# A change to a kernel

A Trainium2 kernel in Tile for eight cores. Each change is traced through the code before it is run; then its result is given, and at the end why.

## The inputs

From the reference program:

~~~python
kernel_name = 'mk_early_fusion_d1_tok_img1024_r4_2694e1'
~~~

The reference program's inputs, by name, type and shape, before any split over the cores:

~~~text
x: bfloat16 [8, 128, 128, 3]
txt: bfloat16 [8, 128, 256]
L0_tok_W: bfloat16 [768, 256]
L0_attn_Wq: bfloat16 [256, 256]
L0_attn_gq: bfloat16 [256]
L0_attn_bq: bfloat16 [256]
L0_attn_Wk: bfloat16 [256, 256]
L0_attn_gk: bfloat16 [256]
L0_attn_bk: bfloat16 [256]
L0_attn_Wv: bfloat16 [256, 256]
L0_attn_gv: bfloat16 [256]
L0_attn_bv: bfloat16 [256]
L0_attn_Wp: bfloat16 [256, 256]
L0_attn_bp: bfloat16 [256]
L0_ffn_W_fc: bfloat16 [1024, 256]
L0_ffn_ln_w: bfloat16 [1024]
L0_ffn_ln_b: bfloat16 [1024]
L0_ffn_W_proj: bfloat16 [256, 1024]
~~~

## The kernel

This version passes the check below.

~~~python
import contextlib
from concourse import mybir, masks
from concourse.replica_groups import (
    PhysicalAddress,
    get_dma_mask_from_physical,
    logical_to_physical_core_id,
)
BF = mybir.dt.bfloat16
F32 = mybir.dt.float32
ALU = mybir.AluOpType
ACT = mybir.ActivationFunctionType
AX = mybir.AxisListType
ET = mybir.EngineType
B = ("core_a", "core_b", "hbm")
NH = 1024
P = 96
def input_shard_spec():
    return {
        "x": (B, None, None, None),
        "txt": (B, None, None),
        "L0_ffn_W_fc": (B, None),
        "L0_ffn_W_proj": (None, B),
        "L0_ffn_ln_w": (B,),
        "L0_ffn_ln_b": (B,),
    }
def rank_address(arm, r):
    phys = logical_to_physical_core_id(arm.logical - arm.logical % 8 + r, arm.node_id_4)
    return PhysicalAddress.from_phys(phys, node_id=arm.node_id_4)
def kernel(tc, ins, outs):
    nc = tc.nc
    out = outs[0]
    V, S, G, T, SP = nc.vector, nc.scalar, nc.gpsimd, nc.tensor, nc.sync
    with contextlib.ExitStack() as es:
        sb = es.enter_context(tc.sbuf_pool(name="sb", bufs=1))
        tp = es.enter_context(tc.psum_pool(name="tp", bufs=2))
        mm = es.enter_context(tc.psum_pool(name="mm", bufs=2))
        big = es.enter_context(tc.psum_pool(name="big", bufs=3))
        st = es.enter_context(tc.psum_pool(name="st", bufs=1))
        es.enter_context(tc.manual_schedule(engines={ET.PE, ET.Activation, ET.DVE, ET.Pool, ET.SP}))
        x_sb = sb.tile([128, 512], BF, name="x_sb")
        wt = sb.tile([112, 8, 256], BF, name="wt")
        hA = sb.tile([P, 256], BF, name="hA")
        hB = sb.tile([P, 256], BF, name="hB")
        wn = sb.tile([128, 4, 2, 256], BF, name="wn")
        wfc = sb.tile([128, 256], BF, name="wfc")
        wpj = sb.tile([128, 2, 128], BF, name="wpj")
        vl = sb.tile([32, 128], BF, name="vl")
        vb = sb.tile([32, 128], BF, name="vb")
        bp = sb.tile([P, 256], BF, name="bp")
        junk = sb.tile([128, 256], BF, name="junk")
        eps = sb.tile([128, 1], F32, name="eps")
        V.memset(junk[:], 0.0)
        V.memset(eps[:], 1e-5)
        scr = sb.tile([128, 1], F32, name="scr")
        S.activation(scr[:], eps[:], ACT.Abs_reciprocal_sqrt)
        V.memset(x_sb[:, 0:64], 0.0)
        V.memset(x_sb[:, 448:512], 0.0)
        V.memset(wt[0:16], 0.0)
        V.memset(vl[:], 0.0)
        V.memset(vb[:], 0.0)
        SP.dma_start(out=x_sb[:, 64:448], in_=ins["x"][0].rearrange("p w c -> p (w c)"))
        SP.dma_start(out=wt[16:112], in_=ins["L0_tok_W"].rearrange("(g p) h -> p g h", g=8))
        SP.dma_start(out=hB[:], in_=ins["txt"][0, 32:128])
        SP.dma_start(out=hA[64:96], in_=ins["txt"][0, 0:32])
        SP.dma_start(out=wfc[:], in_=ins["L0_ffn_W_fc"][:, :])
        SP.dma_start(out=wpj[:], in_=ins["L0_ffn_W_proj"].rearrange("(k p) h -> p k h", p=128))
        for i, n in enumerate("qkv"):
            SP.dma_start(out=wn[:, i], in_=ins["L0_attn_W" + n].rearrange("(k p) d -> p k d", p=128))
        SP.dma_start(out=wn[:, 3], in_=ins["L0_attn_Wp"].rearrange("(k p) d -> p k d", p=128))
        SP.dma_start(out=bp[:], in_=ins["L0_attn_bp"].rearrange("(o d) -> o d", o=1).broadcast_to([P, 256]))
        for i, n in enumerate(("ffn_ln_w", "ffn_ln_b")):
            SP.dma_start(out=vl[i:i + 1], in_=ins["L0_" + n].rearrange("(k p) -> k p", p=128))
        for i, n in enumerate(("gq", "gk", "gv", "bq", "bk", "bv")):
            SP.dma_start(out=vb[2 * i:2 * i + 2], in_=ins["L0_attn_" + n].rearrange("(k p) -> k p", p=128))
        ident = sb.tile([128, 128], BF, name="ident")
        masks.make_identity(nc, ident[:])
        stt = st.tile([128, 512], F32, name="st")
        def warm(n):
            for _ in range(n):
                T.matmul(stt[:, 256:512], junk[:, 0:128], junk[:], start=True, stop=True)
        perm = sb.tile([128, 2, 8, 8], BF, name="perm")
        V.tensor_copy(perm[:], ident[:].rearrange("p (i g t) -> p t g i", g=8, t=2))
        xT = sb.tile([128, 9 * 64], BF, name="xT")
        V.memset(xT[:, 512:576], 0.0)
        ones_f = sb.tile([128, 128], F32, name="ones_f")
        V.memset(ones_f[:], 1.0)
        ones_b = sb.tile([128, 1], BF, name="ones_b")
        V.memset(ones_b[:], 1.0)
        flo = sb.tile([128, 1], F32, name="flo")
        V.memset(flo[:], 0.5e-6 / 8)
        mhalf = sb.tile([128, 6], F32, name="mhalf")
        V.memset(mhalf[:], -0.5)
        gs = sb.tile([128, 8, 2], F32, name="gs")
        bsv = sb.tile([128, 8, 6], F32, name="bsv")
        bs = sb.tile([128, 8, 8], F32, name="bs")
        wg = sb.tile([128, 8, 518], BF, name="wg")
        fg = [sb.tile([P, 7, 256], BF, name="fg%d" % c) for c in range(2)]
        cc_es = contextlib.ExitStack()
        cc = cc_es.enter_context(tc.collective(
            replica_groups=[list(range(8))],
            shared_outs=[gs[:], bsv[:], bs[:], wg[:], fg[0][:], fg[1][:]], sems=7))
        g = sb.tile([128, 8, 2, P + 1], BF, name="g")
        G.memset(g[:, :, :, P:P + 1], 1.0)
        qT = sb.tile([128, 518], BF, name="qT")
        G.memset(qT[:, 512:518], 1.0)
        bmask = sb.tile([128, 2, 128], BF, name="bmask")
        G.memset(bmask[:], 0.25)
        bm3 = bmask[:].rearrange("p a (j e) -> p a j e", e=16)
        G.affine_select(out=bm3, in_=bm3, pattern=[[0, 2], [-16, 8], [0, 16]], compare_op=ALU.is_ge, fill=0.0,
                        base=0, channel_multiplier=1)
        G.affine_select(out=bm3, in_=bm3, pattern=[[0, 2], [16, 8], [0, 16]], compare_op=ALU.is_ge, fill=0.0,
                        base=15, channel_multiplier=-1)
        xnT = sb.tile([128, 2, 2 * P], BF, name="xnT")
        s6 = sb.tile([P, 4, 6], F32, name="s6")
        mv = sb.tile([P, 4, 2], F32, name="mv")
        rs = sb.tile([P, 4], F32, name="rs")
        xn = sb.tile([P, 4, 256], BF, name="xn")
        def ln_rstd(i):
            S.activation(rs[:, i:i + 1], mv[:, i, 1:2], ACT.Abs_reciprocal_sqrt, bias=eps[:P])
        def ln_apply(src, i):
            V.tensor_scalar(xn[:, i], src, mv[:, i, 0:1], rs[:, i:i + 1], op0=ALU.subtract, op1=ALU.mult)
        def ln_T(p, i):
            for k in range(2):
                T.transpose(p[:, k], xn[:, i, k * 128:(k + 1) * 128], ident[:P, :P])
        warm(9)
        for t in range(2):
            p = tp.tile([128, 8, 64], F32, name="tp")
            pv = p[:].rearrange("c g (i j) -> c g i j", j=8)
            for j in range(8):
                c0 = 64 + 48 * j - (16, 64)[t]
                T.matmul(pv[:, :, :, j], x_sb[:, c0:c0 + 128], perm[:, t], start=True, stop=True)
            sl = slice(64 * t, 64 * t + 64)
            for h in range(2):
                (V.tensor_copy if t == 0 else S.copy)(
                    xT[sl, 256 * h:256 * h + 256], p[sl, 4 * h:4 * h + 4].rearrange("c g k -> c (g k)"))
        warm(3)
        hp = mm.tile([P, 256], F32, name="mm")
        for gi in range(8):
            T.matmul(hp[:], xT[0:112, gi * 64:gi * 64 + P], wt[:, gi], start=(gi == 0), stop=(gi == 7))
        V.bn_stats(s6[:, 1], hB[:])
        V.bn_aggr(mv[:, 1], s6[:, 1])
        ln_rstd(1)
        ln_apply(hB[:], 1)
        V.bn_stats(s6[64:96, 0], hA[64:96])
        pB = mm.tile([128, 2, P], BF, name="mm")
        ln_T(pB, 1)
        gl = sb.tile([128, 2], F32, name="gl")
        ab = sb.tile([128, 256], BF, name="ab")
        S.activation(ab[:], wfc[:], ACT.Abs, accum_out=gl[:, 0:1])
        S.activation(ab[:], wpj[:].rearrange("p k h -> p (k h)"), ACT.Abs, accum_out=gl[:, 1:2])
        cc.remote_dma_broadcast_einops(gs[:], gl[:], remote_sem=cc.sems[0], repeat="R p f -> S p R f")
        cc.wait_inc(cc.sems[0], 16, acquire=[gs[:]])
        wT = sb.tile([128, 4, 2, 256], BF, name="wT")
        def w_T(w, pool, name, copy):
            p = pool.tile([128, 2, 256], BF, name=name)
            for k in range(2):
                for eb in range(2):
                    T.transpose(p[:, k, eb * 128:(eb + 1) * 128],
                                wn[:, w, eb, k * 128:(k + 1) * 128], ident[:])
            return lambda: copy(wT[:, w], p[:])
        ev_q = w_T(0, tp, "tp", S.copy)
        ev_k = w_T(1, tp, "tp", S.copy)
        ev_v = w_T(2, big, "big", V.tensor_copy)
        qkv = [None] * 3
        for w in (2, 0, 1):
            qkv[w] = big.tile([128, 2, 2 * P], F32, name="big")
        bst = sb.tile([128, 4, 6], F32, name="bst")
        bl = sb.tile([128, 8], F32, name="bl")
        blv = sb.tile([128, 6], F32, name="blv")
        V.memset(blv[:], 0.0)
        def qkv_mm(w, eb, c):
            for k in range(2):
                T.matmul(qkv[w][:, eb, c * P:(c + 1) * P], wT[:, w, k, eb * 128:(eb + 1) * 128],
                         xnT[:, k, c * P:(c + 1) * P], start=(k == 0), stop=(k == 1))
        V.bn_stats(s6[0:64, 0], hp[0:64])
        V.bn_aggr(mv[:, 0], s6[:, 0])
        S.copy(hA[0:64], hp[0:64])
        ln_rstd(0)
        ev_q()
        V.tensor_copy(xnT[:, :, P:2 * P], pB[:])
        ln_apply(hA[:], 0)
        ev_v()
        pA = mm.tile([128, 2, P], BF, name="mm")
        T.matmul(stt[:, 0:16], ones_f[:], gs[:].rearrange("p r f -> p (r f)"), start=True, stop=True)
        ln_T(pA, 0)
        ev_p = w_T(3, tp, "tp", S.copy)
        V.tensor_copy(xnT[:, :, 0:P], pA[:])
        th = sb.tile([128, 2, 8], F32, name="th")
        tpos = sb.tile([128, 2], F32, name="tpos")
        for i in range(2):
            S.activation(th[:, i], stt[:, 0:16].rearrange("p (r f) -> p f r", f=2)[:, i], ACT.Identity,
                         scale=0.5 / (256 * NH), bias=flo[:], accum_out=tpos[:, i:i + 1])
        ev_k()
        ev_p()
        for w, c in ((2, 1), (0, 1), (2, 0), (0, 0), (1, 1), (1, 0)):
            for eb in range(2):
                qkv_mm(w, eb, c)
        qn = sb.tile([128, 2, 256], BF, name="qn")
        qb = sb.tile([128, 2, 256], BF, name="qb")
        ws = (wfc[:], wpj[:].rearrange("p k h -> p (k h)"))
        qa = sb.tile([128, 256], BF, name="qa")
        def q_lo(i):
            V.tensor_scalar(qb[:, i], ws[i], -1.0, tpos[:, i:i + 1], op0=ALU.mult, op1=ALU.is_gt)
        q_lo(0)
        V.tensor_scalar(qa[:], ws[0], tpos[:, 0:1], None, op0=ALU.is_gt)
        q_lo(1)
        G.tensor_sub(qn[:, 0], qa[:], qb[:, 0])
        sq = sb.tile([128, 4, 2 * P], BF, name="sq")
        e2 = sb.tile([128, 2], F32, name="e2")
        bl3 = bl[:].rearrange("p (j t) -> p j t", t=2)
        for eb in range(2):
            S.activation(sq[:, 2 * eb], qkv[1][:, eb], ACT.Identity, scale=1.0 / 192, accum_out=bl3[:, 2 + eb, 0:1])
            S.activation(sq[:, 2 * eb + 1], qkv[1][:, eb], ACT.Square, scale=192.0 ** -0.5,
                         accum_out=bl3[:, 2 + eb, 1:2])
        for eb in range(2):
            V.bn_stats(bst[:, eb], qkv[2][:, eb])
        for eb in range(2):
            V.bn_aggr(blv[:, 3 * eb:3 * eb + 2], bst[:, eb])
        cc.remote_dma_broadcast_einops(bsv[:], blv[:], remote_sem=cc.sems[6], repeat="R p f -> S p R f")
        cc.wait_inc(cc.sems[6], 16, acquire=[bsv[:]])
        for eb in range(2):
            V.bn_stats(bst[:, 2 + eb], qkv[0][:, eb])
        for eb in range(2):
            V.bn_aggr(bl3[:, eb], bst[:, 2 + eb])
        V.tensor_mul(e2[:], bl3[:, 0:2, 0], bl3[:, 0:2, 0])
        V.tensor_add(bl3[:, 0:2, 1], bl3[:, 0:2, 1], e2[:])
        cc.remote_dma_broadcast_einops(bs[:], bl[:], remote_sem=cc.sems[1], repeat="R p f -> S p R f")
        cc.wait_inc(cc.sems[1], 16, acquire=[bs[:]])
        qp = [tp.tile([128, 2, 128], BF, name="tp")]
        def q_T(i):
            for k in range(2):
                T.transpose(qp[i][:, k], qn[:, i, k * 128:(k + 1) * 128], ident[:])
        q_T(0)
        S.copy(qT[:, 0:256], qp[0][:].rearrange("p a b -> p (a b)"))
        py = []
        def residual(h):
            py.append(mm.tile([P, 256], F32, name="mm"))
            T.matmul(py[-1][:], ident[:P, :P], h[:], start=True, stop=False)
            T.matmul(py[-1][:], ident[:P, :P], bp[:], start=False, stop=False)
        residual(hA)
        vp = mm.tile([128, 2, 32], BF, name="mm")
        for i, t in enumerate((vl, vb)):
            T.transpose(vp[:, i], t[:], ident[:32, :32])
        lnv = sb.tile([128, 1], F32, name="lnv")
        lnvb = sb.tile([128, 2], BF, name="lnvb")
        gm = sb.tile([128, 2, 6], F32, name="gm")
        b4 = sb.tile([128, 6], F32, name="b4")
        S.activation(b4[:], vp[:, 1, 6:12], ACT.Copy, scale=4.0, bias=-4.0)
        S.mul(gm[:, 0], vp[:, 1, 0:6], 4.0 * 8 ** 0.5)
        S.mul(lnv[:], vp[:, 0, 0:1], NH ** 0.5)
        S.mul(lnvb[:, 0:1], vp[:, 0, 0:1], NH ** 0.5)
        S.copy(lnvb[:, 1:2], vp[:, 0, 1:2])
        S.activation(scr[:], eps[:], ACT.Sigmoid)
        qp.append(tp.tile([128, 2, 128], BF, name="tp"))
        bsum = sb.tile([128, 2, 6], F32, name="bsum")
        bv = sb.tile([128, 6], F32, name="bv")
        br = sb.tile([128, 6], F32, name="br")
        sc = sb.tile([128, 2, 6], F32, name="sc")
        bi = sb.tile([128, 6], F32, name="bi")
        v_, qk_ = slice(4, 6), slice(0, 4)
        def var(js, step):
            if step == 0:
                V.scalar_tensor_tensor(bv[:, js], bsum[:, 0, js], 1.0 / 8, bsum[:, 0, js], op0=ALU.mult, op1=ALU.mult)
            elif step == 1:
                V.tensor_sub(bv[:, js], bsum[:, 1, js], bv[:, js])
            else:
                V.tensor_scalar(bv[:, js], bv[:, js], 0.0, 8e-5, op0=ALU.max, op1=ALU.add)
        def bpow(js):
            G.tensor_tensor(br[:, js], bv[:, js], mhalf[:, 0:2], op=ALU.pow)
        def gmean(js):
            V.scalar_tensor_tensor(gm[:, 1, js], bsum[:, 0, js], 1.0 / 8, gm[:, 0, js], op0=ALU.mult, op1=ALU.mult)
        def coef_s(js, n=2):
            V.tensor_mul(sc[:, :, js], gm[:, :, js], br[:, js].unsqueeze(1).broadcast_to([128, 2, n]))
        def coef_b(js):
            V.tensor_sub(bi[:, js], b4[:, js], sc[:, 1, js])
        qpT = sb.tile([128, 256], BF, name="qpT")
        pub = stt[:, 80:84]
        qps = qp[1][:].rearrange("p a b -> p (a b)")
        bv3 = bsv[:].rearrange("p r (e t) -> p r e t", t=3)
        V.tensor_mul(bv3[:, :, :, 2], bv3[:, :, :, 0], bv3[:, :, :, 0])
        V.tensor_reduce(bsum[:, 0, v_], bv3[:, :, :, 0].rearrange("p r e -> p e r"), axis=AX.X, op=ALU.add)
        V.tensor_reduce(bsum[:, 1, v_], bv3[:, :, :, 1:3].rearrange("p r e t -> p e r t"), axis=AX.XY, op=ALU.add)
        for step in range(3):
            var(v_, step)
        bpow(v_)
        V.scalar_tensor_tensor(qn[:, 1], ws[1], tpos[:, 1:2], qb[:, 1], op0=ALU.is_gt, op1=ALU.subtract)
        warm(8)
        q_T(1)
        residual(hB)
        V.tensor_reduce(bsum[:, :, qk_], bs[:].rearrange("p r (j t) -> p t j r", t=2), axis=AX.X, op=ALU.add)
        var(qk_, 0)
        gmean(v_)
        var(qk_, 1)
        coef_s(v_)
        var(qk_, 2)
        for eb in range(2):
            bpow(slice(eb, 4, 2))
        coef_b(v_)
        V.tensor_copy(qpT[:], qps)
        V.tensor_scalar(qT[:, 256:512], qps, lnv[:], None, op0=ALU.mult)
        gmean(qk_)
        for k in range(2):
            T.matmul(pub[:, 2 * k:2 * k + 2], qpT[:, k * 128:(k + 1) * 128], lnvb[:], start=True, stop=True)
        V.tensor_copy(qT[:, 513:517], pub[:])
        cc.remote_dma_broadcast_einops(wg[:], qT[:], remote_sem=cc.sems[2], repeat="R p f -> S p R f")
        cc.wait_inc(cc.sems[2], 16, acquire=[wg[:]])
        coef_s(slice(0, 4, 2))
        coef_b(slice(0, 4, 2))
        vT = sb.tile([128, 2, 2 * P], BF, name="vT")
        qs = sb.tile([128, 2, 2 * P], BF, name="qs")
        ks = sb.tile([128, 2, 2 * P], BF, name="ks")
        vs = sb.tile([P, 2, 2, 128], BF, name="vs")
        vv = sb.tile([128, 2, 128], BF, name="vv")
        M = sb.tile([128, 2, 256], BF, name="M")
        qk = sb.tile([128, 2, 2 * P], BF, name="qk")
        def sig(d, w, eb):
            j = 2 * w + eb
            S.activation(d[:, eb], qkv[w][:, eb], ACT.Sigmoid, bias=bi[:, j:j + 1], scale=sc[:, 0, j:j + 1])
        pt = [tp.tile([P, 2, 128], BF, name="tp") for _ in range(2)]
        pm = []
        for eb in range(2):
            sig(vT, 2, eb)
            for c in range(2):
                T.transpose(pt[eb][:, c], vT[:, eb, c * P:(c + 1) * P], ident[:])
            V.tensor_copy(vs[:, eb], pt[eb][:])
            if eb == 0:
                coef_s(slice(1, 4, 2))
            else:
                coef_b(slice(1, 4, 2))
        for eb in range(2):
            sig(qs, 0, eb)
            sig(ks, 1, eb)
        pvv = (stt[:, 0:128], big.tile([128, 128], F32, name="big")[:])
        for eb in range(2):
            for c in range(2):
                T.matmul(pvv[eb], vs[:, eb, c], vs[:, eb, c], start=(c == 0), stop=(c == 1))
            V.tensor_mul(vv[:, eb], pvv[eb], bmask[:, eb])
        V.tensor_mul(qk[:, 0], qs[:, 0], ks[:, 0])
        for eb in range(2):
            pm.append(tp.tile([128, 256], F32, name="tp"))
            T.matmul(pm[eb][:], vv[:, eb], wT[:, 3, eb], start=True, stop=True)
        V.tensor_copy(M[:, 0], pm[0][:])
        V.tensor_mul(qk[:, 1], qs[:, 1], ks[:, 1])
        S.copy(M[:, 1], pm[1][:])
        for c in range(2):
            for eb in range(2):
                T.matmul(py[c][:], qk[:, eb, c * P:(c + 1) * P], M[:, eb], start=False, stop=(eb == 1))
        x2T = sb.tile([128, 2, 2 * P], BF, name="x2T")
        ubf = sb.tile([128, 4], F32, name="ubf")
        ubc = sb.tile([128, 4], BF, name="ubc")
        V.bn_stats(s6[:, 2], py[0][:])
        V.bn_aggr(mv[:, 2], s6[:, 2])
        ln_rstd(2)
        V.bn_stats(s6[:, 3], py[1][:])
        V.bn_aggr(mv[:, 3], s6[:, 3])
        ln_rstd(3)
        S.activation(scr[:], eps[:], ACT.Gelu)
        warm(7)
        ln_apply(py[0][:], 2)
        V.tensor_reduce(ubf[:], wg[:, :, 513:517].rearrange("p r f -> p f r"), axis=AX.X, op=ALU.add)
        G.tensor_copy(ubc[:], ubf[:])
        seen = sb.tile([128, 4], F32, name="seen")
        for i, t in enumerate((gs, bsv, bs, wg)):
            G.tensor_copy(seen[:, i:i + 1], t[:, 0, 0:1])
        p2 = [tp.tile([128, 2, P], BF, name="tp") for _ in range(2)]
        ln_T(p2[0], 2)
        def half(k):
            ks_ = slice(128 * k, 128 * k + 128)
            V.tensor_scalar(xn[:, 3, ks_], py[1][:, ks_], mv[:, 3, 0:1], rs[:, 3:4], op0=ALU.subtract, op1=ALU.mult)
        half(0)
        V.tensor_copy(x2T[:, :, 0:P], p2[0][:])
        half(1)
        junk2 = sb.tile([P, P], BF, name="junk2")
        s2 = sb.tile([P, 2], F32, name="s2")
        pg = []
        pu = stt[:].rearrange("p (f a b) -> p f a b", f=2, b=128)
        def rows():
            for f in range(2):
                for k in range(2):
                    T.matmul(pu[:, f, k], ubc[:, 2 * k + f:2 * k + f + 1].broadcast_to([128, 128]), ident[:],
                             start=True, stop=True)
        def ffn1(c, j4):
            cs = slice(c * P, (c + 1) * P)
            if True:
                pf = big.tile([128, 4, P], F32, name="big")
                for i in range(4):
                    for k in range(2):
                        T.matmul(pf[:, i], wg[:, 4 * j4 + i, k * 128:(k + 1) * 128], x2T[:, k, cs],
                                 start=(k == 0), stop=(k == 1))
                js = slice(4 * j4, 4 * j4 + 4)
                S.activation(g[:, js, c, 0:P], pf[:], ACT.Gelu)
        ss = []
        def ffn_stats(c):
            ss.append(big.tile([P, P + 1], F32, name="big"))
            for j in range(8):
                T.matmul(ss[c][:], g[:, j, c, 0:P], g[:, j, c], start=(j == 0), stop=(j == 7))
        def ffn2(c, js, h=None):
            hs = slice(None) if h is None else slice(128 * h, 128 * h + 128)
            if js[0] == 0:
                pg.append(mm.tile([P, 256], F32, name="mm") if h else tp.tile([P, 256], F32, name="tp"))
            for j in js:
                T.matmul(pg[-1][:, hs], g[:, j, c, 0:P], wg[:, j, 256:512][:, hs], start=(j == 0),
                         stop=(c == 1 and j == 7))
        mu = sb.tile([P, 2, 256], BF, name="mu")
        mg = sb.tile([P, 2], F32, name="mg")
        vg = sb.tile([P, 2], F32, name="vg")
        rg = sb.tile([P, 2], F32, name="rg")
        f2 = [sb.tile([P, 256], BF, name="f2%d" % c) for c in range(2)]
        def ffn_var(c):
            c1 = slice(c, c + 1)
            s1 = ss[c][:, P:P + 1]
            V.tensor_scalar(mg[:, c1], s1, -1.0 / NH, None, op0=ALU.mult)
            V.scalar_tensor_tensor(junk2[:], ss[c][:, 0:P], NH * 1e-5, ident[:P, :P], op0=ALU.add, op1=ALU.mult,
                                   accum_out=s2[:, c1])
            V.tensor_scalar(vg[:, c1], s1, mg[:, c1], None, op0=ALU.mult)
            V.tensor_scalar(vg[:, c1], s2[:, c1], vg[:, c1], NH * 1e-5, op0=ALU.add, op1=ALU.max)
            G.tensor_tensor(rg[:, c1], vg[:, c1], mhalf[:P, c1], op=ALU.pow)
        def ffn_mean(c):
            S.activation(mu[:, c], ub[:P, 0:256], ACT.Copy, scale=mg[:, c:c + 1])
        def ffn_center(c, hs=slice(None)):
            T.matmul(pg[-1][:, hs], ident[:P, :P], mu[:, c, hs], start=False, stop=(c == 0))
        def ffn_out(c, p, hs=slice(None)):
            V.scalar_tensor_tensor(f2[c][:, hs], p[:, hs], rg[:, c:c + 1], hb[:, c, hs], op0=ALU.mult, op1=ALU.add)
        def send(c):
            o = out[:, c * P:(c + 1) * P, :].rearrange("r p f -> p r f")
            for arm in tc.SwitchCoreId([ET.Pool, ET.SP], n=128):
                me = arm.logical % 8
                to = rank_address(arm, 0)
                if me:
                    mask = get_dma_mask_from_physical(arm.pa.phys, to.phys)
                    cc.remote_dma(fg[c][:, me - 1], f2[c][:], remote_sem=cc.sems[3 + c], pid=to.pnc,
                                  routing_id=to.rid, dma_engine_mask=mask,
                                  local_sem=None if c else cc.sems[5])
                    if c:
                        cc.wait_inc(cc.sems[5], bin(mask).count("1"), acquire_for_writing=[f2[0][:]],
                                    block_collective=True)
                else:
                    n = sum(bin(get_dma_mask_from_physical(rank_address(arm, r).phys, to.phys)).count("1")
                            for r in range(1, 8))
                    SP.dma_start(out=o[:, 0], in_=f2[c][:])
                    cc.wait_inc(cc.sems[3 + c], n, acquire=[fg[c][:]])
                    SP.dma_start(out=o[:, 1:8], in_=fg[c][:])
        ub = sb.tile([128, 512], BF, name="ub")
        hb = sb.tile([P, 2, 256], F32, name="hb")
        rows()
        ffn1(0, 0)
        ln_T(p2[1], 3)
        V.tensor_copy(x2T[:, :, P:2 * P], p2[1][:])
        V.tensor_copy(ub[:], stt[:])
        for c in range(2):
            V.tensor_add(hb[:, c], py[c][:], ub[:P, 256:512])
        ffn1(0, 1)
        ffn1(1, 0)
        ffn1(1, 1)
        ffn_stats(0)
        ffn2(0, range(2))
        ffn_stats(1)
        ffn2(0, range(2, 8))
        ffn_var(0)
        ffn_mean(0)
        ffn_var(1)
        ffn_mean(1)
        ffn_center(0)
        ffn_out(0, pg[0])
        send(0)
        for h in range(2):
            hs = slice(128 * h, 128 * h + 128)
            ffn2(1, range(7), h)
            ffn_center(1, hs)
            ffn2(1, range(7, 8), h)
            ffn_out(1, pg[-1], hs)
        send(1)
        cc_es.close()
~~~

## The check

Each version is built for the chip and then run in the instruction-level simulator with its race detector on. The run must end, and the outputs must be finite and agree with the reference within bounds. A version can fail by a data race, a semaphore race, a deadlock, NaN or inf, wrong values, a read of memory that it has not written, or a refusal by the build. The simulator fills memory that was never written with NaN and refuses most reads of bytes that still belong to an earlier tile. Tile gives a tile its slot at its first write; tiles of one tag take their slots in the order in which the code first writes them, while other ready work may be reordered; a deadlock over slots is found when the kernel is built. The race detector takes semaphore waits and drains, with what follows from them, as order. Queue order serves between TensorE's matmuls and transposes, except in the row-tile case below; on another engine it does not order a compute instruction's write after an earlier compute instruction's read, whatever the distance. It also counts as data races, when nothing orders them, two engines on one PSUM bank and 32-partition quadrant, reads included; two matmuls from different row tiles of one tiling mode into one bank and quadrant; and two Pool instructions in which different Q7 cores both read or both write the same 16 partitions, the cores being counted from each operand's start partition. A wait on an engine's compute instruction covers its earlier compute instructions. Most reads of SBUF or PSUM bytes last written under another tensor's name are refused, padding included.

## Change 1, to the kernel above

~~~diff
--- before.py
+++ after.py
@@ -91,14 +91,23 @@
         mhalf = sb.tile([128, 6], F32, name="mhalf")
         V.memset(mhalf[:], -0.5)
         gs = sb.tile([128, 8, 2], F32, name="gs")
-        bsv = sb.tile([128, 8, 6], F32, name="bsv")
-        bs = sb.tile([128, 8, 8], F32, name="bs")
+        bsv = sb.tile([128, 9, 2, 3], F32, name="bsv")
+        bs = sb.tile([128, 9, 4, 3], F32, name="bs")
+        bl = sb.tile([128, 4, 3], F32, name="bl")
+        blv = sb.tile([128, 2, 3], F32, name="blv")
+        G.memset(blv[:, :, 0], 1.0)
+        G.memset(bl[:, :, 0], 1.0)
+        G.memset(bl[:, 2, 0:1], 192.0)
+        for t, j in ((bsv, 2), (bs, 4)):
+            G.memset(t[:, 8], 0.0)
+            G.memset(t[:, 8, :, 2], 8e-5)
+        G.memset(bs[:, 8, 2, 2:3], 8 * 192e-5)
         wg = sb.tile([128, 8, 518], BF, name="wg")
         fg = [sb.tile([P, 7, 256], BF, name="fg%d" % c) for c in range(2)]
         cc_es = contextlib.ExitStack()
         cc = cc_es.enter_context(tc.collective(
             replica_groups=[list(range(8))],
-            shared_outs=[gs[:], bsv[:], bs[:], wg[:], fg[0][:], fg[1][:]], sems=7))
+            shared_outs=[gs[:], bsv[:, 0:8], bs[:, 0:8], wg[:], fg[0][:], fg[1][:]], sems=7))
         g = sb.tile([128, 8, 2, P + 1], BF, name="g")
         G.memset(g[:, :, :, P:P + 1], 1.0)
         qT = sb.tile([128, 518], BF, name="qT")
@@ -164,10 +173,7 @@
         qkv = [None] * 3
         for w in (2, 0, 1):
             qkv[w] = big.tile([128, 2, 2 * P], F32, name="big")
-        bst = sb.tile([128, 4, 6], F32, name="bst")
-        bl = sb.tile([128, 8], F32, name="bl")
-        blv = sb.tile([128, 6], F32, name="blv")
-        V.memset(blv[:], 0.0)
+        bst = sb.tile([128, 5, 6], F32, name="bst")
         def qkv_mm(w, eb, c):
             for k in range(2):
                 T.matmul(qkv[w][:, eb, c * P:(c + 1) * P], wT[:, w, k, eb * 128:(eb + 1) * 128],
@@ -205,27 +211,26 @@
         V.tensor_scalar(qa[:], ws[0], tpos[:, 0:1], None, op0=ALU.is_gt)
         q_lo(1)
         G.tensor_sub(qn[:, 0], qa[:], qb[:, 0])
-        sq = sb.tile([128, 4, 2 * P], BF, name="sq")
-        e2 = sb.tile([128, 2], F32, name="e2")
-        bl3 = bl[:].rearrange("p (j t) -> p j t", t=2)
-        for eb in range(2):
-            S.activation(sq[:, 2 * eb], qkv[1][:, eb], ACT.Identity, scale=1.0 / 192, accum_out=bl3[:, 2 + eb, 0:1])
-            S.activation(sq[:, 2 * eb + 1], qkv[1][:, eb], ACT.Square, scale=192.0 ** -0.5,
-                         accum_out=bl3[:, 2 + eb, 1:2])
+        sq = sb.tile([128, 2, 2 * P], BF, name="sq")
+        S.activation(sq[:, 0], qkv[1][:, 0], ACT.Identity, scale=-1.0 / 192, accum_out=bl[:, 2, 1:2])
+        S.activation(sq[:, 1], qkv[1][:, 0], ACT.Square, bias=bl[:, 2, 1:2], accum_out=bl[:, 2, 2:3])
         for eb in range(2):
             V.bn_stats(bst[:, eb], qkv[2][:, eb])
         for eb in range(2):
-            V.bn_aggr(blv[:, 3 * eb:3 * eb + 2], bst[:, eb])
-        cc.remote_dma_broadcast_einops(bsv[:], blv[:], remote_sem=cc.sems[6], repeat="R p f -> S p R f")
-        cc.wait_inc(cc.sems[6], 16, acquire=[bsv[:]])
-        for eb in range(2):
-            V.bn_stats(bst[:, 2 + eb], qkv[0][:, eb])
-        for eb in range(2):
-            V.bn_aggr(bl3[:, eb], bst[:, 2 + eb])
-        V.tensor_mul(e2[:], bl3[:, 0:2, 0], bl3[:, 0:2, 0])
-        V.tensor_add(bl3[:, 0:2, 1], bl3[:, 0:2, 1], e2[:])
-        cc.remote_dma_broadcast_einops(bs[:], bl[:], remote_sem=cc.sems[1], repeat="R p f -> S p R f")
-        cc.wait_inc(cc.sems[1], 16, acquire=[bs[:]])
+            V.bn_aggr(blv[:, eb, 1:3], bst[:, eb])
+        cc.remote_dma_broadcast_einops(bsv[:, 0:8].rearrange("p r e t -> p r (e t)"),
+                                       blv[:].rearrange("p e t -> p (e t)"), remote_sem=cc.sems[6],
+                                       repeat="R p f -> S p R f")
+        cc.wait_inc(cc.sems[6], 16, acquire=[bsv[:, 0:8]])
+        locs = ((0, 0, 0), (0, 1, 1), (1, 1, 3))
+        for n, (w, eb, j) in enumerate(locs):
+            V.bn_stats(bst[:, 2 + n], qkv[w][:, eb])
+        for n, (w, eb, j) in enumerate(locs):
+            V.bn_aggr(bl[:, j, 1:3], bst[:, 2 + n])
+        cc.remote_dma_broadcast_einops(bs[:, 0:8].rearrange("p r e t -> p r (e t)"),
+                                       bl[:].rearrange("p e t -> p (e t)"), remote_sem=cc.sems[1],
+                                       repeat="R p f -> S p R f")
+        cc.wait_inc(cc.sems[1], 16, acquire=[bs[:, 0:8]])
         qp = [tp.tile([128, 2, 128], BF, name="tp")]
         def q_T(i):
             for k in range(2):
@@ -246,66 +251,53 @@
         gm = sb.tile([128, 2, 6], F32, name="gm")
         b4 = sb.tile([128, 6], F32, name="b4")
         S.activation(b4[:], vp[:, 1, 6:12], ACT.Copy, scale=4.0, bias=-4.0)
-        S.mul(gm[:, 0], vp[:, 1, 0:6], 4.0 * 8 ** 0.5)
+        S.mul(gm[:, 0], vp[:, 1, 0:6], 4.0)
+        S.mul(gm[:, 1], vp[:, 1, 0:6], -4.0)
+        S.mul(gm[:, 1, 2:3], vp[:, 1, 2:3], 4.0)
         S.mul(lnv[:], vp[:, 0, 0:1], NH ** 0.5)
         S.mul(lnvb[:, 0:1], vp[:, 0, 0:1], NH ** 0.5)
         S.copy(lnvb[:, 1:2], vp[:, 0, 1:2])
         S.activation(scr[:], eps[:], ACT.Sigmoid)
         qp.append(tp.tile([128, 2, 128], BF, name="tp"))
-        bsum = sb.tile([128, 2, 6], F32, name="bsum")
-        bv = sb.tile([128, 6], F32, name="bv")
+        ag = sb.tile([128, 6, 2], F32, name="ag")
+        nm = sb.tile([128, 6], F32, name="nm")
         br = sb.tile([128, 6], F32, name="br")
-        sc = sb.tile([128, 2, 6], F32, name="sc")
+        sc = sb.tile([128, 6], F32, name="sc")
         bi = sb.tile([128, 6], F32, name="bi")
-        v_, qk_ = slice(4, 6), slice(0, 4)
-        def var(js, step):
-            if step == 0:
-                V.scalar_tensor_tensor(bv[:, js], bsum[:, 0, js], 1.0 / 8, bsum[:, 0, js], op0=ALU.mult, op1=ALU.mult)
-            elif step == 1:
-                V.tensor_sub(bv[:, js], bsum[:, 1, js], bv[:, js])
-            else:
-                V.tensor_scalar(bv[:, js], bv[:, js], 0.0, 8e-5, op0=ALU.max, op1=ALU.add)
-        def bpow(js):
-            G.tensor_tensor(br[:, js], bv[:, js], mhalf[:, 0:2], op=ALU.pow)
-        def gmean(js):
-            V.scalar_tensor_tensor(gm[:, 1, js], bsum[:, 0, js], 1.0 / 8, gm[:, 0, js], op0=ALU.mult, op1=ALU.mult)
-        def coef_s(js, n=2):
-            V.tensor_mul(sc[:, :, js], gm[:, :, js], br[:, js].unsqueeze(1).broadcast_to([128, 2, n]))
-        def coef_b(js):
-            V.tensor_sub(bi[:, js], b4[:, js], sc[:, 1, js])
+        def aggr(j):
+            V.bn_aggr(ag[:, j], bsv[:, :, j - 4] if j >= 4 else bs[:, :, j])
+            G.tensor_tensor(br[:, j:j + 1], ag[:, j, 1:2], mhalf[:, j:j + 1], op=ALU.pow)
+        def means(j0, j1, st):
+            V.tensor_mul(nm[:, j0:j1:st], ag[:, j0:j1:st, 0], gm[:, 1, j0:j1:st])
+        def coef(j):
+            js = slice(j, j + 1)
+            V.scalar_tensor_tensor(bi[:, js], nm[:, js], br[:, js], b4[:, js], op0=ALU.mult, op1=ALU.add)
+            V.tensor_mul(sc[:, js], gm[:, 0, js], br[:, js])
         qpT = sb.tile([128, 256], BF, name="qpT")
         pub = stt[:, 80:84]
         qps = qp[1][:].rearrange("p a b -> p (a b)")
-        bv3 = bsv[:].rearrange("p r (e t) -> p r e t", t=3)
-        V.tensor_mul(bv3[:, :, :, 2], bv3[:, :, :, 0], bv3[:, :, :, 0])
-        V.tensor_reduce(bsum[:, 0, v_], bv3[:, :, :, 0].rearrange("p r e -> p e r"), axis=AX.X, op=ALU.add)
-        V.tensor_reduce(bsum[:, 1, v_], bv3[:, :, :, 1:3].rearrange("p r e t -> p e r t"), axis=AX.XY, op=ALU.add)
-        for step in range(3):
-            var(v_, step)
-        bpow(v_)
+        aggr(4)
+        aggr(5)
         V.scalar_tensor_tensor(qn[:, 1], ws[1], tpos[:, 1:2], qb[:, 1], op0=ALU.is_gt, op1=ALU.subtract)
-        warm(8)
+        means(4, 6, 1)
         q_T(1)
         residual(hB)
-        V.tensor_reduce(bsum[:, :, qk_], bs[:].rearrange("p r (j t) -> p t j r", t=2), axis=AX.X, op=ALU.add)
-        var(qk_, 0)
-        gmean(v_)
-        var(qk_, 1)
-        coef_s(v_)
-        var(qk_, 2)
-        for eb in range(2):
-            bpow(slice(eb, 4, 2))
-        coef_b(v_)
+        aggr(0)
+        coef(4)
+        aggr(2)
         V.tensor_copy(qpT[:], qps)
+        coef(5)
         V.tensor_scalar(qT[:, 256:512], qps, lnv[:], None, op0=ALU.mult)
-        gmean(qk_)
         for k in range(2):
             T.matmul(pub[:, 2 * k:2 * k + 2], qpT[:, k * 128:(k + 1) * 128], lnvb[:], start=True, stop=True)
+        means(0, 4, 2)
+        aggr(1)
+        aggr(3)
         V.tensor_copy(qT[:, 513:517], pub[:])
         cc.remote_dma_broadcast_einops(wg[:], qT[:], remote_sem=cc.sems[2], repeat="R p f -> S p R f")
         cc.wait_inc(cc.sems[2], 16, acquire=[wg[:]])
-        coef_s(slice(0, 4, 2))
-        coef_b(slice(0, 4, 2))
+        coef(0)
+        means(1, 4, 2)
         vT = sb.tile([128, 2, 2 * P], BF, name="vT")
         qs = sb.tile([128, 2, 2 * P], BF, name="qs")
         ks = sb.tile([128, 2, 2 * P], BF, name="ks")
@@ -315,7 +307,7 @@
         qk = sb.tile([128, 2, 2 * P], BF, name="qk")
         def sig(d, w, eb):
             j = 2 * w + eb
-            S.activation(d[:, eb], qkv[w][:, eb], ACT.Sigmoid, bias=bi[:, j:j + 1], scale=sc[:, 0, j:j + 1])
+            S.activation(d[:, eb], qkv[w][:, eb], ACT.Sigmoid, bias=bi[:, j:j + 1], scale=sc[:, j:j + 1])
         pt = [tp.tile([P, 2, 128], BF, name="tp") for _ in range(2)]
         pm = []
         for eb in range(2):
@@ -323,10 +315,7 @@
             for c in range(2):
                 T.transpose(pt[eb][:, c], vT[:, eb, c * P:(c + 1) * P], ident[:])
             V.tensor_copy(vs[:, eb], pt[eb][:])
-            if eb == 0:
-                coef_s(slice(1, 4, 2))
-            else:
-                coef_b(slice(1, 4, 2))
+            coef(2 - eb)
         for eb in range(2):
             sig(qs, 0, eb)
             sig(ks, 1, eb)
@@ -335,6 +324,8 @@
             for c in range(2):
                 T.matmul(pvv[eb], vs[:, eb, c], vs[:, eb, c], start=(c == 0), stop=(c == 1))
             V.tensor_mul(vv[:, eb], pvv[eb], bmask[:, eb])
+            if eb == 0:
+                coef(3)
         V.tensor_mul(qk[:, 0], qs[:, 0], ks[:, 0])
         for eb in range(2):
             pm.append(tp.tile([128, 256], F32, name="tp"))
@@ -360,8 +351,8 @@
         V.tensor_reduce(ubf[:], wg[:, :, 513:517].rearrange("p r f -> p f r"), axis=AX.X, op=ALU.add)
         G.tensor_copy(ubc[:], ubf[:])
         seen = sb.tile([128, 4], F32, name="seen")
-        for i, t in enumerate((gs, bsv, bs, wg)):
-            G.tensor_copy(seen[:, i:i + 1], t[:, 0, 0:1])
+        for i, t in enumerate((gs[:, 0, 0:1], bsv[:, 0, 0, 0:1], bs[:, 0, 0, 0:1], wg[:, 0, 0:1])):
+            G.tensor_copy(seen[:, i:i + 1], t)
         p2 = [tp.tile([128, 2, P], BF, name="tp") for _ in range(2)]
         ln_T(p2[0], 2)
         def half(k):
@@ -421,25 +412,27 @@
             T.matmul(pg[-1][:, hs], ident[:P, :P], mu[:, c, hs], start=False, stop=(c == 0))
         def ffn_out(c, p, hs=slice(None)):
             V.scalar_tensor_tensor(f2[c][:, hs], p[:, hs], rg[:, c:c + 1], hb[:, c, hs], op0=ALU.mult, op1=ALU.add)
-        def send(c):
-            o = out[:, c * P:(c + 1) * P, :].rearrange("r p f -> p r f")
+        def send():
+            o = [out[:, c * P:(c + 1) * P, :].rearrange("r p f -> p r f") for c in range(2)]
             for arm in tc.SwitchCoreId([ET.Pool, ET.SP], n=128):
                 me = arm.logical % 8
                 to = rank_address(arm, 0)
                 if me:
                     mask = get_dma_mask_from_physical(arm.pa.phys, to.phys)
-                    cc.remote_dma(fg[c][:, me - 1], f2[c][:], remote_sem=cc.sems[3 + c], pid=to.pnc,
-                                  routing_id=to.rid, dma_engine_mask=mask,
-                                  local_sem=None if c else cc.sems[5])
-                    if c:
-                        cc.wait_inc(cc.sems[5], bin(mask).count("1"), acquire_for_writing=[f2[0][:]],
-                                    block_collective=True)
+                    for c in range(2):
+                        cc.remote_dma(fg[c][:, me - 1], f2[c][:], remote_sem=cc.sems[3 + c], pid=to.pnc,
+                                      routing_id=to.rid, dma_engine_mask=mask,
+                                      local_sem=None if c else cc.sems[5])
+                    cc.wait_inc(cc.sems[5], bin(mask).count("1"), acquire_for_writing=[f2[0][:]],
+                                block_collective=True)
                 else:
                     n = sum(bin(get_dma_mask_from_physical(rank_address(arm, r).phys, to.phys)).count("1")
                             for r in range(1, 8))
-                    SP.dma_start(out=o[:, 0], in_=f2[c][:])
-                    cc.wait_inc(cc.sems[3 + c], n, acquire=[fg[c][:]])
-                    SP.dma_start(out=o[:, 1:8], in_=fg[c][:])
+                    for c in range(2):
+                        SP.dma_start(out=o[c][:, 0], in_=f2[c][:])
+                    for c in range(2):
+                        cc.wait_inc(cc.sems[3 + c], n, acquire=[fg[c][:]])
+                        SP.dma_start(out=o[c][:, 1:8], in_=fg[c][:])
         ub = sb.tile([128, 512], BF, name="ub")
         hb = sb.tile([P, 2, 256], F32, name="hb")
         rows()
@@ -453,21 +446,20 @@
         ffn1(1, 0)
         ffn1(1, 1)
         ffn_stats(0)
-        ffn2(0, range(2))
+        ffn2(0, range(3))
         ffn_stats(1)
-        ffn2(0, range(2, 8))
+        ffn2(0, range(3, 8))
         ffn_var(0)
         ffn_mean(0)
         ffn_var(1)
         ffn_mean(1)
         ffn_center(0)
         ffn_out(0, pg[0])
-        send(0)
         for h in range(2):
             hs = slice(128 * h, 128 * h + 128)
             ffn2(1, range(7), h)
             ffn_center(1, hs)
             ffn2(1, range(7, 8), h)
             ffn_out(1, pg[-1], hs)
-        send(1)
+        send()
         cc_es.close()
~~~

### Trace

1. The hunks, in order.
 - Tiles: `bsv` becomes [128,9,2,3] and `bs` [128,9,4,3]. `bl` [128,4,3] and `blv` [128,2,3] move up. Pool memsets fill the count columns and row 8. `shared_outs` names rows 0:8.
 - `bst` grows to 5 rows; the old `bl`, `blv` and `V.memset(blv[:], 0.0)` go.
 - Statistics: ACT handles only `qkv[1][:,0]`; DVE now also handles `qkv[1][:,1]`. Both broadcasts use merged views; sems[6] and sems[1] stay at 16.
 - Coefficients: `gm` row 1 is written by ACT. `ag` and `nm` replace `bsum` and `bv`, and `sc` becomes [128,6]. `warm(8)` goes.
 - `sig` scale becomes `sc[:, j:j + 1]`. `coef(2 - eb)` sits in the v loop and `coef(3)` in the `pvv` loop.
 - `seen` reads new views.
 - `send` takes both halves in one switch; the `ffn2(0, ...)` split moves from 2 to 3.

2. Memsets. Does each byte of the broadcast sources have a writer? `blv[:, :, 0]` gets 1.0 from Pool and `blv[:, eb,1:3]` comes from `V.bn_aggr`, so all six columns are written. For `bl`, column 0 is 1.0, then 192.0 at j=2. Columns 1:3 come from ACT accumulators at j=2 and from `bn_aggr` at j=0,1,3. All twelve are written. The overlapping Pool memsets all start at partition 0, so each Q7 core keeps its own 16 partitions.

3. Shared rows. Remote writes land in rows 0:8 and row 8 is local, so the bytes are disjoint. `bsv[:, 0:8]` is 48 contiguous floats per partition and merges to [128,8,6]; `bs` merges to [128,8,12]. Both match the flattened sources `blv` (6) and `bl` (12). The waits acquire rows 0:8 before `aggr` reads all nine rows, and row 8 is written under the same name.

4. Arithmetic of the triples. For j≠2 an entry is (1, mean, var). Eight of them plus (0, 0, 8e-5) give a total count of 8 and add 1e-5 to the variance. For j=2, `Identity` with scale -1/192 accumulates -mean, and `Square` with that bias accumulates the squared deviations. The entry is (192, -mean, M2), and 8*192e-5 over 1536 is again 1e-5. `gm[:, 1]` is -4g, and +4g at column 2, which matches the negated mean. The old factor 8 ** 0.5 offset a variance scaled by 8; the new variance is unscaled, so 4.0 agrees.

5. ACT reads its own accumulator: `bias=bl[:, 2, 1:2]` comes right after `accum_out=bl[:, 2, 1:2]`. The Trainium skill's VectorE page warns that such a same-engine read can be stale without a semaphore. Tile records the read-after-write dependency and supplies the semaphore, so program order is not relied on alone.

6. PSUM: `qkv[1]` is 2*192*4 = 1536 bytes, one bank. ACT reads half 0 and `V.bn_stats(bst[:, 4], qkv[1][:, 1])` reads half 1. Is that an unordered pair? The Trainium skill's PSUM page counts reads by two engines in one bank and quadrant as a collision. Tile serializes same-bank pairs of two engines within a tensor. Here the DVE read is traced after the ACT reads and waits for them, and those reads need nothing from that later DVE work. No cycle and no collision.

7. `vp` and the mm slots. The extra `S.mul` reads of `vp` precede `residual(hB)` and need nothing from it, so the slot frees. `gm[:, 1, 2:3]` overwrites a column written by ACT just before; Tile tracks that overlap. Removing `warm(8)` takes away only writes to `stt[:, 256:512]`; `rows()` later writes all 512 columns before `ub` copies them.

8. Writers of each coefficient column, in traced order:
 - `aggr(4)`, `aggr(5)`, `means(4, 6, 1)`, `aggr(0)`, `coef(4)`, `aggr(2)`, `coef(5)`;
 - `means(0, 4, 2)`, `aggr(1)`, `aggr(3)`, `coef(0)`, `means(1, 4, 2)`;
 - in the v loop: eb=0 gives `coef(2)`, eb=1 gives `coef(1)`.
 Each `coef(j)` finds `nm` and `br` column j written earlier. Before the q/k loop, columns 4, 5, 0, 2 and 1 of `sc` and `bi` are therefore written; column 3 is not.

9. Readers. In the v loop `sig(vT, 2, eb)` uses j=4 and 5, both ready. The next loop calls `sig(qs, 0, eb)` and `sig(ks, 1, eb)`. At eb=0 these use j=0 and j=2, both written. At eb=1 they use j=1, written, and j=2*1+1=3.

10. Is column 3 written anywhere before `sig(ks, 1, 1)`? The only writer is `coef(3)`, under `if eb == 0:` after `V.tensor_mul(vv[:, eb], pvv[eb], bmask[:, eb])`. That loop stands after the q/k loop. `sc` and `bi` have no memset and each is one tile of a bufs=1 pool, with no earlier trip. In the old code `coef_s(slice(1,4,2))` and `coef_b(slice(1,4,2))` filled columns 1 and 3 inside the v loop.

11. Could `coef(3)` still run first on the machine? Dependencies follow traced accesses. The ACT read of `bi[:, 3:4]` and `sc[:, 3:4]` is traced first and finds no writer for those bytes. The later DVE write becomes a write after a read and must wait for that ACT instruction. So on every schedule the activation reads unwritten bias and scale. Tile sees `bi` and `sc` as already allocated by the other columns, so a missing slot would not stop the build.

12. Consequence: unwritten bytes hold NaN, so `ks[:, 1]` becomes NaN, then `qk[:, 1]`, both `py` tiles and the outputs.

13. The tail. In `send`, c=0 raises sems[5] and its wait follows both remote DMAs; core 0 waits on sems[3] and sems[4] separately, each with the same n. Both `f2` tiles are complete beforehand. `ffn2(0, range(3))` still starts at 0, and `range(3, 8)` completes j=0..7. `seen` reads columns that were written. Nothing found here.

14. Weighing. The statistics rewrite and the shared-bank read hold. One fault stands and is certain on every schedule: the key activation for eb=1 reads column 3 of `sc` and `bi` before `coef(3)` has written it. The forecast is a read of never-written memory, with NaN as its visible trail.

Verdict before the run: it reads memory that it has not written, or goes out of bounds (chance of passing: 4 in 100).

### Result

The version read memory that it had not written, or went out of bounds.

~~~text
concourse.bass_interp.WorkerFailure: Worker process crashed during simulation: 1 (exit code 1), 2 (exit code 1), 4 (exit code 1), 6 (exit code 1), 7 (exit code 1), 8 (exit code 1)
Worker 1 raised RuntimeError: Attempt to read data for sbuf tensor bi_377 (id: 60) accessed memory that's uninitialized
(The other workers' errors are in this exception's `raised`, and on stderr.)
~~~

## Trying a fix

Steps 9 to 11 found it: worker 1's unwritten read of `bi_377` is likely column 3, the bias of `sig(ks, 1, 1)`. A repair must write column 3 before `sig(ks, 1, 1)` reads it; the place after `coef(1)` does so with its inputs traced. No other coefficient column has this slip.

~~~diff
--- before.py
+++ after.py
@@ -317,4 +317,5 @@
             V.tensor_copy(vs[:, eb], pt[eb][:])
             coef(2 - eb)
+        coef(3)
         for eb in range(2):
             sig(qs, 0, eb)
@@ -325,6 +326,4 @@
                 T.matmul(pvv[eb], vs[:, eb, c], vs[:, eb, c], start=(c == 0), stop=(c == 1))
             V.tensor_mul(vv[:, eb], pvv[eb], bmask[:, eb])
-            if eb == 0:
-                coef(3)
         V.tensor_mul(qk[:, 0], qs[:, 0], ks[:, 0])
         for eb in range(2):
~~~

Column 3 of `bi` and `sc` now has its writer traced before `sig(ks, 1, 1)`, so Tile makes ACT wait for DVE. `aggr(3)` and `means(1, 4, 2)` already precede `coef(3)`, so no cycle forms, and no tile or semaphore count changes. The remaining risk is a fault hidden behind the stop: the hand-built triples giving wrong values, or the joined `send` racing. Both read as sound, so a pass is likely. Chance of passing: 88 in 100.

The patched version passed the check.

The pass confirms the cause and shows no second fault in the simulator; the patched version was not run on a chip. The patch cures the fault: ACT gets a producer for column 3. It gives up the change's placing of `coef(3)` behind the first `vv` product, so DVE now does that work ahead of it. The v loop, beside `coef(2 - eb)`, would also serve.

## Why change 1 failed

The deciding rule is the check's own: bytes that nothing has written may not be read as an activation's bias or scale. In the original kernel `sig(ks, 1, eb)` stood in the same place, and the column 3 that it reads at eb=1 had been filled by `coef_s(slice(1, 4, 2))` and `coef_b(slice(1, 4, 2))` in the v loop.

On a chip. The fault harms there too (not run): the code lets the key sigmoid take leftover bytes as bias and scale.

The trace in hindsight. The forecast was right. Step 10 decided it, by finding that `coef(3)` stands after the q/k loop; steps 8 and 11 hold on recount.

Step 12 is false: "`ks[:, 1]` becomes NaN". The simulator refused the read of `bi`, so that activation produced nothing and no NaN reached `qk`, `py` or an output. Step 14 repeats it in "with NaN as its visible trail"; the printed trail is a RuntimeError about uninitialized memory.

The patched version's pass settles, for the simulator only, the doubts of steps 3 to 7 and 13: the triples and row 8, the accumulator read back as bias, the shared bank of `qkv[1]`, the `vp` slot and the merged `send`.

To carry over. When per-column coefficient work that was done in strided groups is split into single-column calls spread over later loops, list for each column its writer and its first reader in code order, and evaluate the reader's index for every loop trip.
